# Moving the per-tile stores of the residual rows and the normalised rows from the sync engine's DMA queue to the scalar engine's

A Trainium2 kernel in raw Bass, reviewed for correctness before it was run.

## The reference

~~~python
import numpy as np
import jax
import jax.numpy as jnp
def _softmax(x, axis=-1):
    return jax.nn.softmax(x, axis=axis)
def _gelu(x):
    return jax.nn.gelu(x, approximate=True)
def _silu(x):
    return jax.nn.silu(x)
def _sigmoid(x):
    return jax.nn.sigmoid(x)
def _layernorm(x, axis=-1, eps=1e-05):
    m = jnp.mean(x, axis=axis, keepdims=True)
    v = jnp.var(x, axis=axis, keepdims=True)
    return (x - m) / jnp.sqrt(v + eps)
def _scatter_add(tgt, idx, src, axis=0):
    return tgt.at[idx].add(src)
def _segment_sum(src, seg, n):
    return jax.ops.segment_sum(src, seg, n)
kernel_name = 'mk_flamingo_gated_d1_seqx_r4_4e5f4d'
def setup_inputs(seed: int=0):
    np.random.seed(seed)
    _w = jnp.asarray
    def _rec_inputs():
        import jax
        import jax.numpy as jnp
        _rk = jax.random.key(seed)
        x = -0.000125 + 0.9999 * jax.random.normal(jax.random.fold_in(_rk, 1), (8, 256, 512), jnp.float32)
        _lenS = 256 - jax.random.randint(jax.random.fold_in(_rk, 7), (8,), 0, max(1, 256 // 4) + 1, jnp.int32)
        _lenS2 = 256 - jax.random.randint(jax.random.fold_in(_rk, 8), (8,), 0, max(1, 256 // 4) + 1, jnp.int32)
        _ctx_2048P = jax.random.normal(jax.random.fold_in(_rk, 11), (8, 16, 512), jnp.float32)
        _ctx_2048c = jax.random.dirichlet(jax.random.fold_in(_rk, 511), 0.3 * jnp.ones((16,), jnp.float32), (8, 256))
        _ctx_2048t = jnp.einsum('bsk,bkd->bsd', _ctx_2048c, _ctx_2048P)
        _ctx_2048t = _ctx_2048t * jax.lax.rsqrt(jnp.mean(jnp.square(_ctx_2048t)) + 1e-12) * 0.953939
        ctx_2048 = -0.000514642 + 1.00011 * (_ctx_2048t + 0.3 * jax.random.normal(jax.random.fold_in(_rk, 611), (8, 256, 512), jnp.float32))
        _validS = jnp.arange(256)[None, :] < _lenS[:, None]
        _validS2 = jnp.arange(256)[None, :] < _lenS2[:, None]
        _causal = jnp.tril(jnp.ones((256, 256), dtype=bool))
        mask_BxS2_bk0 = jnp.logical_not(jnp.broadcast_to(_validS2[:, :], (8, 256)))
        _g = jax.random.normal(jax.random.fold_in(_rk, 9001), (2, 1), jnp.float32)
        _g = jnp.sign(_g) * jnp.maximum(jnp.abs(_g), 1.0) + (_g == 0) * 1.0
        g_xattn = _g[0]
        g_ffn = _g[1]
        return (x, ctx_2048, mask_BxS2_bk0, g_xattn, g_ffn)
    x, ctx_2048, mask_BxS2_bk0, g_xattn, g_ffn = _rec_inputs()
    def _L0_xattn_setup():
        import jax, jax.numpy as jnp
        import numpy as np
        key = jax.random.key(seed)
        k1, k2, k3 = jax.random.split(key, 3)
        B, S, D, M = (8, 512, 512, 128)
        hidden_states = jax.random.normal(k1, (B, S, D), dtype=jnp.float32)
        memory_tokens = jax.random.normal(k2, (B, M, D), dtype=jnp.float32)
        memory_mask = jax.random.randint(k3, (B, M), 0, 2).astype(jnp.bool_)
        return {'hidden_states': hidden_states, 'memory_tokens': memory_tokens, 'memory_mask': memory_mask}
    _L0_xattn_all = _L0_xattn_setup()
    _L0_xattn_in = {k: v for k, v in _L0_xattn_all.items() if k in ()}
    del _L0_xattn_all
    def _L0_ffn_setup():
        import jax, jax.numpy as jnp
        import numpy as np
        HIDDEN = 512
        INTER = 192
        NUM_EXPERTS = 8
        TOP_K = 2
        BATCH, SEQ = (1, 512)
        key = jax.random.key(seed)
        k_x, k_r, k_g, k_u, k_d = jax.random.split(key, 5)
        sH = 1.0 / np.sqrt(HIDDEN)
        sI = 1.0 / np.sqrt(INTER)
        return {'x': jax.random.normal(k_x, (BATCH, SEQ, HIDDEN), dtype=jnp.float32), 'w_router': jax.random.normal(k_r, (NUM_EXPERTS, HIDDEN), dtype=jnp.float32) * sH, 'w_gate': jax.random.normal(k_g, (NUM_EXPERTS, INTER, HIDDEN), dtype=jnp.float32) * sH, 'w_up': jax.random.normal(k_u, (NUM_EXPERTS, INTER, HIDDEN), dtype=jnp.float32) * sH, 'w_down': jax.random.normal(k_d, (NUM_EXPERTS, HIDDEN, INTER), dtype=jnp.float32) * sI}
    _L0_ffn_all = _L0_ffn_setup()
    _L0_ffn_in = {k: v for k, v in _L0_ffn_all.items() if k in ('w_router', 'w_gate', 'w_up', 'w_down')}
    del _L0_ffn_all
    return {'x': x, 'ctx_2048': ctx_2048, 'mask_BxS2_bk0': mask_BxS2_bk0, 'g_xattn': g_xattn, 'g_ffn': g_ffn, 'L0_ffn_w_router': _L0_ffn_in['w_router'], 'L0_ffn_w_gate': _L0_ffn_in['w_gate'], 'L0_ffn_w_up': _L0_ffn_in['w_up'], 'L0_ffn_w_down': _L0_ffn_in['w_down']}
def reference(x, ctx_2048, mask_BxS2_bk0, g_xattn, g_ffn, L0_ffn_w_router, L0_ffn_w_gate, L0_ffn_w_up, L0_ffn_w_down):
    import jax
    import jax.numpy as jnp
    def _L0_xattn_ref(hidden_states, memory_tokens, memory_mask):
        import jax, jax.numpy as jnp
        import numpy as np
        B, S, D = hidden_states.shape
        scale = 1.0 / jnp.sqrt(jnp.asarray(D, hidden_states.dtype))
        scores = jnp.einsum('bsd,bmd->bsm', hidden_states, memory_tokens) * scale
        neg_inf = jnp.asarray(-1e+30, scores.dtype)
        scores = jnp.where(memory_mask[:, None, :], scores, neg_inf)
        attn = jax.nn.softmax(scores, axis=-1)
        readout = jnp.einsum('bsm,bmd->bsd', attn, memory_tokens)
        valid_b = jnp.any(memory_mask, axis=-1)
        out = jnp.where(valid_b[:, None, None], readout, jnp.zeros_like(readout))
        return out
    def _L0_ffn_ref(x, w_router, w_gate, w_up, w_down):
        import jax, jax.numpy as jnp
        import numpy as np
        HIDDEN = 512
        INTER = 192
        NUM_EXPERTS = 8
        TOP_K = 2
        BATCH, SEQ = (1, 512)
        B, S, H = x.shape
        T = B * S
        xt = x.reshape(T, H)
        probs = jax.nn.softmax(xt @ w_router.T, axis=-1)
        top_v, top_i = jax.lax.top_k(probs, TOP_K)
        top_v = top_v / jnp.sum(top_v, axis=-1, keepdims=True)
        comb = jnp.zeros((T, NUM_EXPERTS), dtype=xt.dtype)
        comb = comb.at[jnp.arange(T)[:, None], top_i].add(top_v)
        g = jnp.einsum('th,eih->tei', xt, w_gate)
        u = jnp.einsum('th,eih->tei', xt, w_up)
        act = jax.nn.silu(g) * u
        out = jnp.einsum('tei,ehi,te->th', act, w_down, comb)
        return out.reshape(B, S, H)
    x = x + jnp.tanh(g_xattn[0]) * _L0_xattn_ref(_layernorm(x, axis=-1), ctx_2048, mask_BxS2_bk0)
    x = x + jnp.tanh(g_ffn[0]) * _L0_ffn_ref(_layernorm(x, axis=-1), L0_ffn_w_router, L0_ffn_w_gate, L0_ffn_w_up, L0_ffn_w_down)
    return x
_drawn_inputs = setup_inputs
def setup_inputs(seed=0):
    import zlib
    import numpy as np
    out = dict(_drawn_inputs(seed))
    spreads = {}
    factors = {}
    for name, (base, spread) in spreads.items():
        noise = np.random.default_rng([zlib.crc32(name.encode()), seed]).standard_normal(out[name].shape)
        drawn = base * np.exp(spread * noise) if base else spread * noise
        out[name] = jnp.asarray(drawn.astype(out[name].dtype))
    for name, factor in factors.items():
        out[name] = (out[name] * factor).astype(out[name].dtype)
    return out
~~~

## The kernel before

This version passed the check below.

Parts that the change does not touch are left out, as marked.

~~~python
import concourse.bass as bass
from concourse import mybir
from concourse.alu_op_type import AluOpType as ALU
from contextlib import ExitStack, nullcontext
B, S, D = 8, 256, 512
T = B * S
E, I = 8, 192
NTK = 16
NT = 39
NTP = 40
NF = 2 * T // 128
KC = 4
DW = 520
NB = 5
ROWS = T + 128 * NB
NU = 5 * E
NST = 8
SPLIT = [0, 1, 1] + [2] * 15 + [1] * 4
NUA = NU - 4
HOLD = [3, 5, 7, 9]
NXT = 7
EPS = 1e-5
RB = 6
AHEAD = 12
SCALE = float(D) ** -0.5
def flamingo(nc, x, ctxn, ctxt, mask, gates, wr, wgu, wd1, wd2, cst, cstb, out):
# ... lines 27 to 31 left out
    ACT = mybir.ActivationFunctionType
    AX = mybir.AxisListType
    x2s = nc.dram_tensor("x2s", [ROWS, DW], fp32, kind="Internal").ap()
    ctx = ExitStack()
    with ctx:
        def sb(name, shape, dt=fp32, where=None):
            return (where or ctx).enter_context(nc.sbuf_tensor(name, shape, dt))
        def pb(name):
            return ctx.enter_context(nc.psum_tensor(name, [128, 512], fp32))
        def sem(name):
            return ctx.enter_context(nc.semaphore(name))
# ... lines 43 to 49 left out
        CS = sb("CS", [128, 525])
# ... lines 51 to 64 left out
        CB = sb("CB", [128, 272], bf16)
        tri = CB[:, 0:128]
        onesb = CB[:, 128:256]
        idb = CB[:, 256:264]
        ebr = CB[:, 264:272]
        WR = sb("WR", [128, KC, E])
        rs1 = sb("rs1", [128, 16])
        rs2 = sb("rs2", [128, 16])
        nb1 = sb("nb1", [128, 16])
        nb2 = sb("nb2", [128, 16])
        mv1 = sb("mv1", [128, 16, 2])
        mv2 = sb("mv2", [128, 16, 2])
        st = sb("st", [128, 2, 6])
        nmx = sb("nmx", [128, 16])
        rsum = sb("rsum", [128, 16])
        rinv = sb("rinv", [128, 16])
        GB = sb("GB", [128, 10])
        comb = sb("comb", [128, 16, E])
        Rn = sb("Rn", [128, 9, E], bf16)
        Rt = sb("Rt", [128, E], bf16)
        MS = sb("MS", [128, 8, 2, E], bf16)
        IXI = sb("IXI", [128, NTP], i32)
        ER = sb("ER", [1, NTP], i32)
        TF = sb("TF", [1, 39])
        TW = sb("TW", [1, 39])
        TN = sb("TN", [1, 3], i32)
        LN = sb("LN", [1, 1], i32)
        lnf = sb("lnf", [1, 1])
        a = ExitStack()
        X = sb("X", [128, NXT, D], where=a)
        CT = sb("CT", [128, 2, KC, S], where=a)
        CX = sb("CX", [128, 2, 2, D], where=a)
        XL = sb("XL", [128, D], where=a)
        XLT = sb("XLT", [128, 2, KC, 128], where=a)
        P = sb("P", [128, 2, S], where=a)
        PT = sb("PT", [128, 2, 2, 128], where=a)
        Y2 = sb("Y2", [128, 2, D], where=a)
        Y2T = sb("Y2T", [128, KC, 128], where=a)
        WS = sb("WS", [128, 2, 512], where=a)
        TA = sb("TA", [128, 4, 128], f32r, where=a)
        TB = sb("TB", [128, 4, 128], f32r, where=a)
        Z = Y2[:].rearrange("p i d -> p (i d)")[:, 0:DW]
        mrow = sb("mrow", [B, S], mybir.dt.uint8, where=a)
        mbf = P[0:B, 0, :]
        mb = sb("mb", [128, S], bf16, where=a)
        gr = sb("gr", [B, 2], where=a)
        gt = sb("gt", [B, 2], where=a)
        va = sb("va", [B, 1], where=a)
        gv = sb("gv", [B, 10], where=a)
        mx = sb("mx", [128, 2, 8], where=a)
        ix = sb("ix", [128, 2, 8], u32, where=a)
        dd = sb("dd", [128, 2, 1], where=a)
        e2 = sb("e2", [128, 2, 1], where=a)
        den = sb("den", [128, 2, 1], where=a)
        cc = sb("cc", [128, 2, 2], where=a)
        OH = sb("OH", [128, 2, 2, E], where=a)
        pc = sb("pc", [128, 2, 2, E], where=a)
        pr = sb("pr", [128, 2, 2, E], where=a)
        sl = sb("sl", [128, 2, 2], where=a)
        Qi = sb("Qi", [128, 2, 2], i32, where=a)
        rr = sb("rr", [128, 2, 2], where=a)
        nti = sb("nti", [128, E], i32, where=a)
        ntf = sb("ntf", [128, E], where=a)
        pn = sb("pn", [128, 2, E], where=a)
        sv = sb("sv", [128, 2], where=a)
        bad = sb("bad", [128, 1], where=a)
        jq = sb("jq", [128, 1], where=a)
        sel = sb("sel", [128, NTP], where=a)
        selE = sb("selE", [128, NTP, E], bf16, where=a)
        eq8 = lte[:, 1, :]
        Tsb = sb("Tsb", [128, 128], where=a)
        zz = P[:, 0, 0:NTP]
        a.close()
        b_ = ExitStack()
        NX = 6
        XG = sb("XG", [128, NX, DW], where=b_)
        XTh = sb("XTh", [128, 2, KC, 128], f32r, where=b_)
        XTl = sb("XTl", [128, 2, KC, 128], f32r, where=b_)
        SG = sb("SG", [128, 2, I], where=b_)
        H = sb("H", [128, 2, 256], where=b_)
        HTh = sb("HTh", [128, 2, 2, 128], f32r, where=b_)
        HTl = sb("HTl", [128, 2, 2, 128], f32r, where=b_)
        EJ = sb("EJ", [128, NTP, E], where=b_)
        cj8 = sb("cj8", [128, 2, E], where=b_)
        cj = sb("cj", [128, 4], where=b_)
        YT = sb("YT", [128, NB, D], where=b_)
        b_.close()
        A0, A1, S0, S1, PO, PL, PC, PTB = [pb(n) for n in ("A0", "A1", "S0", "S1", "PO", "PL", "PC", "PTB")]
        SC = [S0, S1]
        def LG(b):
            return PL if b < B - 1 else A0
        s_c = sem("s_c")
        s_m = sem("s_m")
        s_cb2 = sem("s_cb2")
        s_x = [sem(f"s_xb{i}") for i in range(NXT)]
        s_ct = [sem(f"s_ct{i}") for i in range(2)]
        s_cx = [sem(f"s_cx{i}") for i in range(2)]
        s_ws = [sem(f"s_ws{i}") for i in range(NST)]
        s_z = sem("s_z")
        s_zd = sem("s_zd")
        s_d = sem("s_d")
        s_gt = sem("s_gt")
        s_gv = sem("s_gv")
        s_gb = sem("s_gb")
        s_gbc = sem("s_gbc")
        s_mb = sem("s_mb")
        s_st1 = sem("s_st1")
        s_rs1 = sem("s_rs1")
        s_xl = sem("s_xl")
        s_nb1 = sem("s_nb1")
        s_nb2 = sem("s_nb2")
        s_t1 = sem("s_t1")
        s_xt = sem("s_xt")
        s_sc = sem("s_sc")
        s_mx = sem("s_mx")
        s_ex = sem("s_ex")
        s_tp = sem("s_tp")
        s_pt = sem("s_pt")
        s_pv = sem("s_pv")
        s_x2 = sem("s_x2")
        s_st2 = sem("s_st2")
        s_rs2 = sem("s_rs2")
        s_y2 = sem("s_y2")
        s_t2 = sem("s_t2")
        s_y2t = sem("s_y2t")
        s_rt = sem("s_rt")
        s_lc = sem("s_lc")
        s_dd = sem("s_dd")
        s_e2 = sem("s_e2")
        s_ms = sem("s_ms")
        s_rn = sem("s_rn")
        s_ms0 = sem("s_ms0")
        s_cum = sem("s_cum")
        s_cr = sem("s_cr")
        s_cb = sem("s_cb")
        s_oh = sem("s_oh")
        s_tab = sem("s_tab")
        s_wh = sem("s_wh")
        s_wl = sem("s_wl")
        s_so = [sem(f"s_so{i}") for i in range(4)]
        s_sy = [sem(f"s_sy{i}") for i in range(2)]
        s_scb = sem("s_scb")
        s_cnt = sem("s_cnt")
        s_tsb = sem("s_tsb")
        s_sel = sem("s_sel")
        s_ixp = sem("s_ixp")
        s_ixi = sem("s_ixi")
        s_erp = sem("s_erp")
        s_er = sem("s_er")
        s_tn = sem("s_tn")
        s_ln = sem("s_ln")
        s_ejp = sem("s_ejp")
        s_ej = sem("s_ej")
        s_g = [sem(f"s_g{i}") for i in range(NX)]
        s_tx = sem("s_tx")
        s_xh = sem("s_xh")
        s_xlo = sem("s_xlo")
        s_gu = sem("s_gu")
        s_sg = sem("s_sg")
        s_h = sem("s_h")
        s_th = sem("s_th")
        s_hh = sem("s_hh")
        s_hl = sem("s_hl")
        s_dn = sem("s_dn")
        s_cj = sem("s_cj")
        s_y = sem("s_y")
        s_add = [sem(f"s_add{i}") for i in range(NB)]
        block = ctx.enter_context(nc.Block())
        def part(u):
            return u // 5, (u % 5 if u < NU - 5 else (u - 1) % 5)
        def wunit(u):
            e, n = part(u)
            if n < 3:
                c = slice(1536 * e + 512 * n, 1536 * e + 512 * n + 512)
                return wgu[3 * e + n], WGlf[:, c].bitcast(fp32), WGhf[:, c], WGlf[:, c]
            if n == 4:
                return wd2[e], WS[:, e % 2, :], WD2[:, e, :], WD2[64:128, e, :]
            return wd1[e], WD1l[:, e, :].bitcast(fp32), WD1h[:, e, :], WD1l[:, e, :]
        def units(s):
            return range(*[min(NUA, sum(SPLIT[:max(0, n)])) for n in (s, s + 1)])
        STEPS = NTK + 9
        def tiles_of(eng):
            eng.wait_ge(s_ln, 1)
            return eng.value_load(LN[0:1, 0:1], min_val=NF, max_val=NT)
        def lives(eng, n, j):
            return eng.If(n > j) if j >= NF else nullcontext()
        @block.sync
        def _(sp):
            def loadx(k):
                if k >= NXT:
                    sp.wait_ge(s_so[(k - NXT) % 4], 16 * ((k - NXT) // 4 + 1))
                    sp.wait_ge(s_y2, k - NXT + 1)
                sp.dma_start(X[:, k % NXT, :], x[k // 2][:, k % 2, :]).then_inc(s_x[k % NXT], 16)
            def loadct(b):
                if b >= 2:
                    sp.wait_ge(s_sc, 2 * (b - 1))
                sp.dma_start(CT[:, b % 2, :, :], ctxt[b]).then_inc(s_ct[b % 2], 16)
            def loadcx(b):
                if b >= 2:
                    sp.wait_ge(s_pv, 2 * (b - 1))
                sp.dma_start(CX[:, b % 2, :, :], ctxn[b]).then_inc(s_cx[b % 2], 16)
            def rows(to, k):
                return to[k // 2 * S:(k // 2 + 1) * S, :].rearrange("(p i) d -> p i d", i=2)[:, k % 2, :]
            def loadw(u):
                if part(u)[1] == 4 and u >= 10:
                    sp.wait_ge(s_wl, 5 * part(u)[0] - 5)
                sp.dma_start(wunit(u)[1], wunit(u)[0]).then_inc(s_ws[u % NST], 16)
            loadx(0)
            sp.dma_start(CS[:, :], cst).then_inc(s_c, 16)
            sp.dma_start(mrow[:], mask).then_inc(s_m, 16)
            sp.dma_start(gr[:, :], gates).then_inc(s_m, 16)
            sp.dma_start(CB[:, :], cstb).then_inc(s_cb2, 16)
            loadx(1)
            loadct(0)
            loadcx(0)
            loadx(2)
            sp.dma_start(WR[:, :, :], wr).then_inc(s_cb2, 16)
            loadx(3)
            loadct(1)
            loadcx(1)
            for u in units(1):
                loadw(u)
            for k in range(4, NXT):
                loadx(k)
            sp.wait_ge(s_z, 1)
            for i in range(NB):
                r = slice(T + 128 * i, T + 128 * i + 128)
                sp.dma_start(x2s[r, :], Z).then_inc(s_zd, 16)
                sp.dma_start(out[r, :], Z[:, 0:D]).then_inc(s_zd, 16)
            for s in range(STEPS + 2):
                if s % 2 == 1 and 2 <= (s + 1) // 2 < B:
                    loadct((s + 1) // 2)
                if s % 2 == 0 and 2 <= s // 2 < B:
                    loadcx(s // 2)
                if NXT <= s + 3 < NTK:
                    loadx(s + 3)
                for u in units(s + 2):
                    loadw(u)
                if s == NTK + 3:
                    for u in range(NUA, NU):
                        loadw(u)
                k = s - 4
                if 0 <= k < NTK:
                    sp.wait_ge(s_y2, k + 1)
                    sp.dma_start(rows(x2s, k)[:, 0:D], Y2[:, k % 2, :]).then_inc(s_sy[k % 2], 16)
                k = s - 3
                if 0 <= k < NTK:
                    sp.wait_ge(s_x2, k + 1)
                    sp.dma_start(rows(out, k), X[:, k % NXT, :]).then_inc(s_so[k % 4], 16)
                if s >= 9 and s % 2 == 1 and (s - 9) // 2 < B:
                    b = (s - 9) // 2
                    sp.wait_ge(s_cb, b + 1)
                    sp.dma_start(x2s[b * S:(b + 1) * S, D:DW].rearrange("(p i) d -> p i d", i=2),
                                 comb[:, 2 * b:2 * b + 2, :]).then_inc(s_scb, 16)
        @block.gpsimd
        def _(pool):
            pool.memset(Z, 0.0).then_inc(s_z, 1)
            pool.wait_ge(s_c, 16)
            last = [None]
            def settle():
                if last[0]:
                    pool.wait_ge(*last[0])
            def rstd(mv, k, rs, s_in, s_out):
                last[0] = (s_out, k + 1)
                pool.wait_ge(s_in, k + 1)
                pool.tensor_tensor(out=rs[:, k:k + 1], in0=mv[:, k, 1:2], in1=mhalf, op=ALU.pow).then_inc(s_out, 1)
            def lo(u):
                pool.wait_ge(s_wh, u + 1)
                _, raw, hi, low = wunit(u)
                half = part(u)[1] == 4
                p = slice(64, 128) if half else slice(0, 128)
                if half:
                    settle()
                pool.tensor_tensor(out=low, in0=raw[p], in1=hi[p].bitcast(fp32), op=ALU.subtract).then_inc(s_wl, 1)
                last[0] = (s_wl, u + 1)
                if half:
                    settle()
            rstd(mv1, 0, rs1, s_st1, s_rs1)
            rstd(mv1, 1, rs1, s_st1, s_rs1)
            for s in range(STEPS):
                if s != NTK + 2:
                    for u in units(s - 1)[0:1]:
                        lo(u)
                if 0 <= s - 3 < NTK:
                    rstd(mv2, s - 3, rs2, s_st2, s_rs2)
                for u in units(s - 1)[0 if s == NTK + 2 else 1:]:
                    lo(u)
                if s + 2 < NTK:
                    rstd(mv1, s + 2, rs1, s_st1, s_rs1)
            pool.wait_ge(s_ixi, 1)
            pool.wait_ge(s_zd, 32 * NB)
            pool.wait_ge(s_sy[0], 16 * 8)
            pool.wait_ge(s_sy[1], 16 * 8)
            pool.wait_ge(s_scb, 16 * 8)
            for i in range(4):
                pool.wait_ge(s_so[i], 16 * 4)
            def gather(j):
                if j >= NX:
                    pool.wait_ge(s_tx, j - NX + 1)
                    pool.wait_ge(s_cj, j - NX + 1)
                pool.indirect_dma_start(out=XG[:, j % NX, :], out_offset=None, in_=x2s,
                                        in_offset=bass.IndirectOffsetOnAxis(ap=IXI[:, j:j + 1], axis=0))\
                    .then_inc(s_g[j % NX], 16)
            def landed(n):
                for i in range(NB):
                    if (n + NB - 1 - i) // NB:
                        pool.wait_ge(s_add[i], 16 * ((n + NB - 1 - i) // NB))
            def fence(j):
                with pool.If((turns[(j - 1) // 13] & (1 << (j - 1) % 13)) != 0):
                    landed(j)
            for j in range(NX):
                gather(j)
            pool.wait_ge(s_tn, 1)
            turns = [pool.value_load(TN[0:1, g:g + 1], min_val=0, max_val=(1 << 13) - 1) for g in range(3)]
            live = tiles_of(pool)
            for j in range(NT):
                with lives(pool, live, j):
                    pool.wait_ge(s_y, j + 1)
                    if j:
                        fence(j)
                    pool.indirect_dma_start(out=out, out_offset=bass.IndirectOffsetOnAxis(ap=IXI[:, j:j + 1], axis=0),
                                            in_=YT[:, j % NB, :], in_offset=None, compute_op=ALU.add)\
                        .then_inc(s_add[j % NB], 16)
                    if j + NX < NT:
                        gather(j + NX)
                    if j in HOLD:
                        lo(NUA + HOLD.index(j))
            landed(NF)
            for j in range(NF, NT):
                with lives(pool, live, j):
                    pool.wait_ge(s_add[j % NB], 16 * (j // NB + 1))
            for j in range(NT - NX, NT):
                with lives(pool, live, j - NX):
                    pool.wait_ge(s_g[j % NX], 16 * (j // NX + 1))
        @block.scalar
        def _(act):
            act.wait_ge(s_m, 32)
            act.activation(gt[:, :], gr[:, :], ACT.Tanh).then_inc(s_gt, 1)
            def ev1(k):
                act.wait_ge(s_t1, k + 1)
                if k >= 2:
                    act.wait_ge(s_sc, k - 1)
                act.activation(XLT[:, k % 2, :, :], A0[:, :].rearrange("p (k c) -> p k c", k=KC), ACT.Copy)\
                    .then_inc(s_xt, 1)
            def exp(k):
                act.wait_ge(s_mx, k + 1)
                if k >= 2:
                    act.wait_ge(s_tp, k - 1)
                act.activation(P[:, k % 2, :], SC[k % 2][:, 0:S], ACT.Exp, bias=nmx[:, k:k + 1], scale=SCALE,
                               accum_out=rsum[:, k:k + 1]).then_inc(s_ex, 1)
            def evp(k):
                act.wait_ge(s_tp, k + 1)
                if k >= 2:
                    act.wait_ge(s_pv, k - 1)
                act.activation(PT[:, k % 2, :, :], SC[k % 2][:, 256:512].rearrange("p (k c) -> p k c", k=2),
                               ACT.Copy).then_inc(s_pt, 1)
            def ev2(k):
                act.wait_ge(s_t2, k + 1)
                if k >= 1:
                    act.wait_ge(s_rt, k)
                act.activation(Y2T[:, :, :], A1[:, :].rearrange("p (k c) -> p k c", k=KC), ACT.Copy)\
                    .then_inc(s_y2t, 1)
            def xln(k):
                act.wait_ge(s_nb1, k + 1)
                if k:
                    act.wait_ge(s_t1, k)
                act.activation(XL[:, :], X[:, k % NXT, :], ACT.Identity, bias=nb1[:, k:k + 1],
                               scale=rs1[:, k:k + 1]).then_inc(s_xl, 1)
            def x2ln(k):
                act.wait_ge(s_nb2, k + 1)
                if k == 0:
                    act.wait_ge(s_zd, 32 * NB)
                if k >= 2:
                    act.wait_ge(s_t2, k - 1)
                    act.wait_ge(s_sy[k % 2], 16 * (k // 2))
                act.activation(Y2[:, k % 2, :], X[:, k % NXT, :], ACT.Identity, bias=nb2[:, k:k + 1],
                               scale=rs2[:, k:k + 1]).then_inc(s_y2, 1)
            def hi(u):
                act.wait_ge(s_ws[u % NST], 16 * (u // NST + 1))
                act.activation(wunit(u)[2], wunit(u)[1], ACT.Copy).then_inc(s_wh, 1)
            xln(0)
            for s in range(STEPS):
                if 0 <= s - 4 < NTK:
                    ev2(s - 4)
                if s < NTK:
                    ev1(s)
                if s + 1 < NTK:
                    xln(s + 1)
                if 0 <= s - 2 < NTK:
                    evp(s - 2)
                if s >= 7 and s % 2 == 1 and (s - 7) // 2 < B:
                    b = (s - 7) // 2
                    act.wait_ge(s_dd, b + 1)
                    if b:
                        act.wait_ge(s_cb, b)
                    act.activation(e2[:, :, :], dd[:, :, :], ACT.Exp).then_inc(s_e2, 1)
                if 0 <= s - 3 < NTK:
                    x2ln(s - 3)
                if 0 <= s - 1 < NTK:
                    exp(s - 1)
                for u in units(s):
                    hi(u)
            act.activation(rsum[:, 0:1], rinv[:, 0:1], ACT.Silu)
            act.wait_ge(s_ejp, 1)
            act.wait_ge(s_ixi, 1)
            act.activation(EJ[:, :, :], PL[:, 0:NTP * E].rearrange("p (j e) -> p j e", e=E), ACT.Copy,
                           scale=GB[:, 8:9])\
                .then_inc(s_ej, 1)
            def xhi(j):
                act.wait_ge(s_tx, j + 1)
                if j >= 2:
                    act.wait_ge(s_gu, j - 1)
                act.activation(XTh[:, j % 2, :, :], (A0, A1)[j % 2][:, :].rearrange("p (k c) -> p k c", k=KC),
                               ACT.Copy).then_inc(s_xh, 1)
            def silu(j):
                act.wait_ge(s_gu, j + 1)
                if j >= 2:
                    act.wait_ge(s_h, j - 1)
                act.activation(SG[:, j % 2, :], SC[j % 2][:, 0:I], ACT.Silu).then_inc(s_sg, 1)
            def hhi(j):
                act.wait_ge(s_th, j + 1)
                if j >= 2:
                    act.wait_ge(s_dn, j - 1)
                act.activation(HTh[:, j % 2, :, :], (PC, PTB)[j % 2][:, 0:256].rearrange("p (k c) -> p k c", k=2),
                               ACT.Copy).then_inc(s_hh, 1)
            def yev(j):
                act.wait_ge(s_dn, j + 1)
                act.wait_ge(s_cj, j + 1)
                if j >= NB:
                    act.wait_ge(s_add[j % NB], 16 * (j // NB))
                act.activation(YT[:, j % NB, :], (PO, PL)[j % 2][:, :], ACT.Copy, scale=cj[:, j % 4:j % 4 + 1])\
                    .then_inc(s_y, 1)
            xhi(0)
            live = None
            for j in range(NT):
                with lives(act, live, j):
                    silu(j)
                    if j == AHEAD:
                        live = tiles_of(act)
                    if j + 1 < NT:
                        xhi(j + 1)
                    if j >= 1:
                        yev(j - 1)
                    hhi(j)
                    if j + 1 in HOLD:
                        hi(NUA + HOLD.index(j + 1))
            for j in range(NF, NT + 1):
                with act.If(live == j):
                    yev(j - 1)
        @block.vector
        def _(dve):
            chain = [0]
            def link(ins):
                chain[0] += 1
                ins.then_inc(s_d, 1)
                dve.wait_ge(s_d, chain[0])
            dve.memset(MS[:, :, :, :], 0.0).then_inc(s_ms0, 1)
            dve.memset(Rn[:, 0, :], 0.0).then_inc(s_rn, 1)
            dve.memset(mb[:, :], 0.0)
            link(dve.memset(gv[:, :], 0.0))
            def mark(ins):
                chain[0] += 1
                ins.then_inc(s_d, 1)
                return chain[0]
            def need(n):
                dve.wait_ge(s_d, n)
            def stats(src, mv, k, s_out):
                n = mark(dve.bn_stats(st[:, k % 2, :], src))
                yield
                need(n)
                n = mark(dve.bn_aggr(mv[:, k, :], st[:, k % 2, :]))
                yield
                need(n)
                dve.tensor_scalar(mv[:, k, 1:2], mv[:, k, 1:2], EPS, None, ALU.add).then_inc(s_out, 1)
                yield
            def st1(k):
                dve.wait_ge(s_x[k % NXT], 16 * (k // NXT + 1))
                yield from stats(X[:, k % NXT, :], mv1, k, s_st1)
            def nbias(mv, rs, nb, k, s_in, s_out):
                dve.wait_ge(s_in, k + 1)
                dve.tensor_scalar(nb[:, k:k + 1], mv[:, k, 0:1], rs[:, k:k + 1], -1.0, ALU.mult, ALU.mult)\
                    .then_inc(s_out, 1)
                yield
            def rowmax(k):
                dve.wait_ge(s_sc, k + 1)
                n = mark(dve.reduce_max(nmx[:, k:k + 1], SC[k % 2][:, 0:S], AX.X))
                yield
                need(n)
                dve.tensor_scalar(nmx[:, k:k + 1], nmx[:, k:k + 1], -SCALE, None, ALU.mult).then_inc(s_mx, 1)
                yield
            done = {}
            def norm(k):
                if k == 0:
                    dve.wait_ge(s_gb, 1)
                    dve.tensor_copy(GB[:, :], PC[:, 0:10]).then_inc(s_gbc, 1)
                    dve.wait_ge(s_gbc, 1)
                dve.wait_ge(s_ex, k + 1)
                n = mark(dve.reciprocal(rinv[:, k:k + 1], rsum[:, k:k + 1]))
                yield
                need(n)
                n = mark(dve.tensor_tensor(rinv[:, k:k + 1], rinv[:, k:k + 1], GB[:, k // 2:k // 2 + 1], ALU.mult))
                done[k] = n
                yield
            def x2(k):
                need(done[k])
                dve.wait_ge(s_pv, k + 1)
                xt = X[:, k % NXT, :]
                dve.scalar_tensor_tensor(out=xt, in0=PO[:, :], scalar=rinv[:, k:k + 1], in1=xt,
                                         op0=ALU.mult, op1=ALU.add).then_inc(s_x2, 1)
                yield
                dve.wait_ge(s_x2, k + 1)
                yield from stats(xt, mv2, k, s_st2)
            def top2(b):
                dve.wait_ge(s_rt, 2 * b + 2)
                for i in range(2):
                    n = mark(dve.max(out=mx[:, i, :], in_=LG(b)[:, 8 * i:8 * i + 8]))
                    yield
                need(n)
                for i in range(2):
                    last = dve.max_index(out=ix[:, i, :], in_max=mx[:, i, :], in_values=LG(b)[:, 8 * i:8 * i + 8])
                    if i == 0:
                        yield
                last.then_inc(s_lc, 1)
                yield
                if b:
                    dve.wait_ge(s_e2, b)
                dve.tensor_tensor(dd[:, :, :], mx[:, :, 1:2], mx[:, :, 0:1], ALU.subtract).then_inc(s_dd, 1)
                yield
            def ranks(b):
                dve.wait_ge(s_lc, b + 1)
                n = mark(dve.tensor_tensor(OH[:, :, :, :], io8,
                                           ix[:, :, 0:2].unsqueeze(3).to_broadcast([128, 2, 2, E]), ALU.is_equal))
                yield
                need(n)
                dve.tensor_tensor(MS[:, b, :, :], OH[:, :, 0, :], OH[:, :, 1, :], ALU.add).then_inc(s_ms, 1)
                yield
                if b >= RB:
                    return
                dve.wait_ge(s_ms, b + 1)
                dve.wait_ge(s_rn, b + 1)
                n = mark(dve.tensor_tensor(Rt[:, :], Rn[:, b, :], MS[:, b, 0, :], ALU.add))
                yield
                need(n)
                dve.tensor_tensor(Rn[:, b + 1, :], Rt[:, :], MS[:, b, 1, :], ALU.add).then_inc(s_rn, 1)
                yield
            def slots(b):
                dve.wait_ge(s_cum, b + 1)
                dve.tensor_tensor(pr[:, :, :, :], OH[:, :, :, :],
                                  PC[:, 0:16].rearrange("p (i e) -> p i e", i=2).unsqueeze(2)
                                  .to_broadcast([128, 2, 2, E]), ALU.mult).then_inc(s_cr, 1)
                yield
                dve.wait_ge(s_cr, b + 1)
                n = mark(dve.reduce_sum(sl[:, :, :], pr[:, :, :, :], AX.X))
                yield
                need(n)
                n = mark(dve.tensor_scalar(Qi[:, :, :], sl[:, :, :], 1.0 / 128, -0.49609375, ALU.mult, ALU.add))
                yield
                need(n)
                n = mark(dve.scalar_tensor_tensor(out=rr[:, :, :], in0=Qi[:, :, :], scalar=-128.0, in1=sl[:, :, :],
                                                  op0=ALU.mult, op1=ALU.add))
                yield
                if b:
                    dve.wait_ge(s_tab, b)
                dve.tensor_tensor(TA[:, :, :], io128.unsqueeze(1).to_broadcast([128, 4, 128]),
                                  Qi[:, :, :].rearrange("p i k -> p (i k)").unsqueeze(2).to_broadcast([128, 4, 128]),
                                  ALU.is_equal)
                yield
                need(n)
                for i in range(2):
                    for k in range(2):
                        dve.tensor_scalar(TB[:, 2 * i + k, :], io128, rr[:, i, k:k + 1],
                                          tv[:, 2 * b + i:2 * b + i + 1], ALU.is_equal, ALU.mult).then_inc(s_oh, 1)
                        yield
            def coefs(b):
                dve.wait_ge(s_e2, b + 1)
                n = mark(dve.tensor_scalar(den[:, :, :], e2[:, :, :], 1.0, None, ALU.add))
                yield
                need(n)
                n = mark(dve.reciprocal(cc[:, :, 0:1], den[:, :, :]))
                yield
                need(n)
                n = mark(dve.tensor_tensor(cc[:, :, 1:2], cc[:, :, 0:1], e2[:, :, :], ALU.mult))
                yield
                need(n)
                n = mark(dve.tensor_tensor(pc[:, :, :, :], OH[:, :, :, :],
                                           cc[:, :, :].unsqueeze(3).to_broadcast([128, 2, 2, E]), ALU.mult))
                yield
                need(n)
                dve.tensor_tensor(comb[:, 2 * b:2 * b + 2, :], pc[:, :, 0, :], pc[:, :, 1, :], ALU.add)\
# ... lines 654 to 688 left out
            def weave(main, every):
                def step():
                    while side:
                        if next(side[0], side) is not side:
                            return
                        side.pop(0)
                wait = 0
# ... lines 696 to 796 left out
        def _(pe):
# ... lines 798 to 824 left out
            def pv(k):
# ... lines 826 to 828 left out
                if k:
                    pe.wait_ge(s_x2, k)
                for c in range(2):
                    m = pe.matmul(PO[:, :], PT[:, k % 2, c, :], CX[:, b % 2, c, :], start=(c == 0), stop=(c == 1))
                m.then_inc(s_pv, 1)
            def t2(k):
                pe.wait_ge(s_y2, k + 1)
                if k:
                    pe.wait_ge(s_y2t, k)
                for c in range(KC):
                    m = pe.transpose(A1[:, 128 * c:128 * c + 128], Y2[:, k % 2, 128 * c:128 * c + 128], ident)
                m.then_inc(s_t2, 1)
            def rt(k):
# ... lines 842 to 876 left out
            for s in range(STEPS):
# ... lines 878 to 915 left out
                if s >= 9 and s % 2 == 1 and (s - 9) // 2 < B:
                    if s == 2 * B + 7:
                        pe.wait_ge(s_sel, 1)
                        pe.wait_ge(s_x2, NTK)
                        pe.matmul(PO[0:1, 0:NTP], eq, sel[:, :], start=True, stop=True).then_inc(s_erp, 1)
                    tab((s - 9) // 2)
# ... lines 922 to 929 left out
            def expert(j):
                return pe.value_load(ER[0:1, j:j + 1], min_val=0, max_val=E - 1)
            def tx(j):
                pe.wait_ge(s_g[j % NX], 16 * (j // NX + 1))
# ... lines 934 to 994 left out
def _consts():
# ... lines 996 to 1002 left out
    c[:, 272:304] = np.tile(np.arange(8), 4)[None, :]
# ... lines 1004 to 1012 left out
    c[:, 486:525] = 2.0 ** (np.arange(39) % 13)[None, :]
    return c
def kernel(**inputs):
    import numpy as np
# ... lines 1017 to 1045 left out
    for name, v in arrays.items():
        feed[f"in_{name}"] = v
        args.append(nc.dram_tensor(f"in_{name}", v.shape, mybir.dt.from_np(v.dtype), kind="ExternalInput").ap())
    args.append(nc.dram_tensor("out_0", (ROWS, D), mybir.dt.float32, kind="ExternalOutput").ap())
    flamingo(nc, *args)
    r = run_bass_kernel_spmd(nc, [feed], core_ids=[0])
    return r.results[0]["out_0"][0:T].reshape(B, S, D)
~~~

## The change

The per-tile stores of `Y2` into `x2s` and of `X` into `out` leave the sync engine's program and are issued by the scalar engine, through a helper `stores(s)` placed after `xln(s + 1)` in every step. The scalar engine already produces `Y2`, so its wait on `s_y2` is nearly free. The sync engine no longer stalls on per-tile results for these stores, so it can run ahead with context, activation and weight loads. Semaphores, destinations and counts stay as they were.

~~~diff
--- before.py
+++ after.py
@@ -262,10 +262,8 @@
             def loadcx(b):
                 if b >= 2:
                     sp.wait_ge(s_pv, 2 * (b - 1))
                 sp.dma_start(CX[:, b % 2, :, :], ctxn[b]).then_inc(s_cx[b % 2], 16)
-            def rows(to, k):
-                return to[k // 2 * S:(k // 2 + 1) * S, :].rearrange("(p i) d -> p i d", i=2)[:, k % 2, :]
             def loadw(u):
                 if part(u)[1] == 4 and u >= 10:
                     sp.wait_ge(s_wl, 5 * part(u)[0] - 5)
                 sp.dma_start(wunit(u)[1], wunit(u)[0]).then_inc(s_ws[u % NST], 16)
@@ -302,16 +300,8 @@
                     loadw(u)
                 if s == NTK + 3:
                     for u in range(NUA, NU):
                         loadw(u)
-                k = s - 4
-                if 0 <= k < NTK:
-                    sp.wait_ge(s_y2, k + 1)
-                    sp.dma_start(rows(x2s, k)[:, 0:D], Y2[:, k % 2, :]).then_inc(s_sy[k % 2], 16)
-                k = s - 3
-                if 0 <= k < NTK:
-                    sp.wait_ge(s_x2, k + 1)
-                    sp.dma_start(rows(out, k), X[:, k % NXT, :]).then_inc(s_so[k % 4], 16)
                 if s >= 9 and s % 2 == 1 and (s - 9) // 2 < B:
                     b = (s - 9) // 2
                     sp.wait_ge(s_cb, b + 1)
                     sp.dma_start(x2s[b * S:(b + 1) * S, D:DW].rearrange("(p i) d -> p i d", i=2),
@@ -397,8 +387,19 @@
                 with lives(pool, live, j - NX):
                     pool.wait_ge(s_g[j % NX], 16 * (j // NX + 1))
         @block.scalar
         def _(act):
+            def rows(to, k):
+                return to[k // 2 * S:(k // 2 + 1) * S, :].rearrange("(p i) d -> p i d", i=2)[:, k % 2, :]
+            def stores(s):
+                k = s - 4
+                if 0 <= k < NTK:
+                    act.wait_ge(s_y2, k + 1)
+                    act.dma_start(rows(x2s, k)[:, 0:D], Y2[:, k % 2, :]).then_inc(s_sy[k % 2], 16)
+                k = s - 3
+                if 0 <= k < NTK:
+                    act.wait_ge(s_x2, k + 1)
+                    act.dma_start(rows(out, k), X[:, k % NXT, :]).then_inc(s_so[k % 4], 16)
             act.wait_ge(s_m, 32)
             act.activation(gt[:, :], gr[:, :], ACT.Tanh).then_inc(s_gt, 1)
             def ev1(k):
                 act.wait_ge(s_t1, k + 1)
@@ -449,8 +450,9 @@
                 if s < NTK:
                     ev1(s)
                 if s + 1 < NTK:
                     xln(s + 1)
+                stores(s)
                 if 0 <= s - 2 < NTK:
                     evp(s - 2)
                 if s >= 7 and s % 2 == 1 and (s - 7) // 2 < B:
                     b = (s - 7) // 2
~~~

## The check

The check is the build for the chip, then a run in the instruction-level simulator with its race detector on. The run must end, and the outputs must be finite and agree with the reference within bounds. The ways it can end:

A. it passes
B. a data race: two accesses to the same memory (SBUF, PSUM or DRAM) that nothing orders, a PSUM bank conflict among them
C. a semaphore race: a wait that different increments can meet, or an increment or clear that is not ordered with a wait and can change what the wait sees
D. deadlock or hang: instructions wait on each other for ever, whether the build finds the cycle, the simulator stops, or the run times out
E. NaN or inf turns up in an output or on the way
F. wrong values: finite, but they differ from the reference by more than the check allows
G. a read of memory that was never written or still holds another tile's data, or an access out of bounds
H. the build refuses the kernel: no space, an operand or instruction that the hardware rules do not allow, or a check of the builder such as low-precision accumulation
I. the chip stops the program with an error

## The review, before the run

**Stores.** `stores(s)` covers k = 0..15 for both targets, because STEPS is 25. Each `s_so[i]` still receives four increments of 16 and each `s_sy[i]` eight, which matches the pool's waits of 64 and 128. The row ranges are disjoint from the zeroed tail rows and from the comb columns `D:DW`. HWDGE stores from ACT are legal.

**Y2.** Store k waits `s_y2 >= k+1`. `x2ln(k+2)` waits `s_sy[k % 2]` before it overwrites the slot. Safe.

**X.** Store k waits `s_x2 >= k+1`. `loadx(k+7)` waits for that store and for `s_y2`. Safe.

**s_so reuse.** Store k+4 shares the semaphore that `loadx(k+7)` waits on. Store k+4 is issued in ACT step k+7. Before it, ACT has run `xln(k+8)`, or `xln(15)` at the end, which depends on an SP load issued at or after that wait. Ordered.

**Deadlock.** ACT step s now waits for `x2(s-3)` before `evp(s-2)` and the `e2` exponential. `x2(s-3)` needs `exp(s-3)` and `evp(s-3)`, both from earlier steps. A cycle needs hidden PE or DVE order to put `pv(s-3)` or `x2(s-3)` behind `evp(s-2)` or behind `coefs` of that step. The comb store at step 2b+9 suggests that `coefs(b)` comes later. A moderate risk remains.

**What SP lost.** The deleted `sp.wait_ge(s_y2, …)` and `sp.wait_ge(s_x2, …)` also paced `loadw`. Units u and u+8 share `s_ws[u % NST]`, and `hi(u)` waits for `16 * (u // NST + 1)`. Load u+8 must therefore come after `hi(u)` has passed its wait, or after load u has landed. Otherwise 16 of the counted increments could belong to the later load.

- For s <= 12, `loadx(s+3)` waits for `x2ln(s-4)` in ACT step s-1. That follows `hi` of `units(s-2)`, which is exactly what is needed. Safe.
- From s = 13 there is no `loadx`. What remains is `s_sc >= 12` at s = 13, `s_pv >= 12` at s = 14, the `s_wl` waits of part-4 units, and `s_cb` at odd steps.
- At s = 14, `pv(11)` implies ACT step 13, so units 28 and 29 are covered.
- At s = 19, unit 35 waits `s_wl >= 30`. That covers units 0 to 29, hence loads 36 and 37.
- Loads 38 and 39 follow at once and reuse the semaphores of units 30 and 31, whose `hi` runs at the end of ACT step 17.

**Is load 38 ordered after `hi(30)`?** `lo(29)` sits in pool step 17 just after `rstd(mv2, 14)`. `hi(30)` comes after `x2ln(14)`, which needs that same rstd. So `lo(29)` cannot depend on `hi(30)`.

The other recent SP wait is `s_cb >= 5`. ACT itself waits for that value before the `e2` exponential of step 17, ahead of `hi(30)`, so it cannot imply `hi(30)` either. The step-19 wait `s_cb >= 6` comes after the loads.

Nothing therefore orders load 38's increments on `s_ws[6]` after the wait for 64, and load 39 has the same problem on `s_ws[7]`. The Trainium skill's "DMA: Bandwidth & Descriptors" page warns of this pattern: two DMAs in flight on one semaphore can jointly fill the count.

Before the change, SP had also waited for `x2ln(14)` and `x2(15)` in step 18. Through PE order, `x2(15)` could place SP after the start of ACT step 18, hence past `hi(31)`. That PE order is hidden, so it is an inference. In real time load 30 has probably landed long before, so the values would likely be right. A detector working from ordering would still object.

**Numerics, shapes and initialisation** are unchanged. `WS` reuse is still guarded by `s_wl`, `CT` by `s_sc` and `CX` by `s_pv`.

Least trusted place: `loadw` for the last units on SP, against `hi`'s wait on `s_ws[u % NST]`.

Chances: A 29%, B 6%, C 50%, D 11%, E 0.5%, F 1%, G 1%, H 1%, I 0.5%.

Forecast: C

## The result

The version failed with a semaphore race.

~~~text
SemaphoreRace: Activation (I-1581) waits for semaphore $114 s_ws0 >= 64, which can be met by SP (I-157) (incremented it to 64) and also by SP (I-174) (incremented it to 80): on hardware the wait may pass after either.
~~~

## The repair

A later version passed the same check. Against the failing version:

~~~diff
--- before.py
+++ after.py
@@ -260,18 +260,20 @@
                     sp.wait_ge(s_sc, 2 * (b - 1))
                 sp.dma_start(CT[:, b % 2, :, :], ctxt[b]).then_inc(s_ct[b % 2], 16)
             def loadcx(b):
                 if b >= 2:
                     sp.wait_ge(s_pv, 2 * (b - 1))
                 sp.dma_start(CX[:, b % 2, :, :], ctxn[b]).then_inc(s_cx[b % 2], 16)
             def loadw(u):
                 if part(u)[1] == 4 and u >= 10:
                     sp.wait_ge(s_wl, 5 * part(u)[0] - 5)
+                if u >= NST:
+                    sp.wait_ge(s_wh, u - NST + 1)
                 sp.dma_start(wunit(u)[1], wunit(u)[0]).then_inc(s_ws[u % NST], 16)
             loadx(0)
             sp.dma_start(CS[:, :], cst).then_inc(s_c, 16)
             sp.dma_start(mrow[:], mask).then_inc(s_m, 16)
             sp.dma_start(gr[:, :], gates).then_inc(s_m, 16)
             sp.dma_start(CB[:, :], cstb).then_inc(s_cb2, 16)
             loadx(1)
             loadct(0)
             loadcx(0)
~~~

## Why

**What the wait was.** `hi(u)` waits `act.wait_ge(s_ws[u % NST], 16 * (u // NST + 1))` with `NST = 8`. On `s_ws0` the units are 0, 8, 16, 24 and 32, and their loads raise the semaphore to 16, 32, 48, 64 and 80. The refused wait for 64 is therefore `hi(24)`. The increment to 64 is load 24, and the increment to 80 is load 32.

**Where they stand.** From `SPLIT`, `units(14)` is units 24 and 25, and `units(18)` is unit 32. SP issues `units(s + 2)` in step s, so load 24 is in step 12 and load 32 in step 16. `hi(24)` runs at the end of ACT step 14.

The instruction numbers agree. After load 24, SP issues:
- step 12: load 25;
- step 13: wait, `loadct(7)`, loads 26 and 27, wait, comb store;
- step 14: wait, `loadcx(7)`, load 28, wait, load 29;
- step 15: loads 30 and 31, wait, comb store;
- step 16: load 32.

That is seventeen instructions, and 157 + 17 = 174.

**What is left to order them.** Five SP waits, on four semaphores, remain between the two loads:
- `s_sc >= 12`: visibly needs `ev1(11)`, at ACT step 11.
- `s_pv >= 12`: needs `evp(11)`, in ACT step 13.
- `s_wl >= 20` (unit 29): needs `hi(19)`, in ACT step 11.
- `s_cb >= 3`, then `s_cb >= 4`: the latter needs the `e2` exponential for b = 3, in ACT step 13.

None visibly reaches the end of ACT step 14. The message confirms that no other path does either. SP may thus issue load 32 while `hi(24)` still waits, and either increment can satisfy the wait for 64.

**What the change removed.** Before, SP step 15 also waited `s_y2 >= 12` and `s_x2 >= 13` for the stores, after its loads and before step 16. These throttled `loadw` as a side effect. The printed lines place `x2ln(11)` and `evp(12)` in ACT step 14 ahead of `hi(24)`. The rest of the old ordering is not traced here. That it existed is inferred from the earlier pass. Once the stores moved to ACT, both waits left SP.

**The repair.** The diff adds only `if u >= NST:` and `sp.wait_ge(s_wh, u - NST + 1)`. `hi` increments `s_wh` once per unit, in unit order, from one engine. For u = 32 the wait is `s_wh >= 25`, which means `hi(24)` has completed and so its wait for 64 has passed. At that wait only load 24 could have raised `s_ws0` to 64. The same line holds every load u behind `hi(u - 8)`, including loads 36 to 39.

This is a cure. It adds the missing order and suppresses no report. The later version passed, so the new wait closed no cycle; on these semaphores `hi(u - 8)` needs load u - 8, which SP issued earlier. The stores stay on ACT, so the move itself is kept.

**Not settled.** The message names one pair. Whether other pairs, such as loads 38 and 39 against `hi(30)` and `hi(31)`, were also unordered was not shown. The repair covers them all the same.

## On a chip

It could do harm: the Trainium skill's "DMA: Bandwidth & Descriptors" page says that a DMA's semaphore count arrives in parts and that two DMAs in flight on one semaphore can meet a wait before the first has landed, with stale reads seen on trn2. Here `hi(24)` could then read stale bytes in `WS[:, 0, :]`, but only if load 24 were still in flight when load 32's counts arrive. No chip run of this kernel is shown.

## The review in hindsight

The letter and the mechanism were right. The deciding step was to treat the deleted waits as pacing for another stream: "The deleted `sp.wait_ge(s_y2, …)` and `sp.wait_ge(s_x2, …)` also paced `loadw`", together with the rule that load u+8 must come after `hi(u)` has passed its wait, or after load u has landed.

The pair of lines, `loadw` against `hi`'s wait, was right too, but the units were not the ones that the tool names. After "so units 28 and 29 are covered" the review jumps to "At s = 19, unit 35 waits `s_wl >= 30`". Loads 30 to 34 were never checked, and loads 26 and 27 were passed over too. Load 32, in SP step 16, is the one the tool names. Its last SP waits are `s_pv >= 12`, `s_wl >= 20` and `s_cb >= 4`, and the visible lines take each of them no further than ACT step 13. `hi(24)` is at the end of ACT step 14. Going through every unit from 26 on would have reached it before the loads for units 38 and 39.

## What to carry to other kernels

When DMA stores move from one engine's program to another, the waits in front of them go too, and those waits may have been the only pacing for other DMAs in the old program. For each semaphore used in rotation, check that the issuer of load u + N waits, directly or through a chain, until the consumer of load u has passed its wait, or until load u has landed. Work this out for every remaining trip, above all after other paced loads have run out, and prefer an explicit wait on the consumer's own counter.
